# A change to a kernel

A Trainium2 kernel in Tile for eight cores. Each change is traced through the code before it is run; then its result is given, and at the end why.

## The inputs

From the reference program:

~~~python
kernel_name = 'mk_prb_d2_jaxref_r8_ee9512'
~~~

The reference program's inputs, by name, type and shape, before any split over the cores:

~~~text
L0_attn_x: bfloat16 [8, 512, 128]
L0_attn_kernel: bfloat16 [3, 16, 128, 64]
L0_attn_WO: bfloat16 [1, 1024, 128]
L0_ffn_W_r: bfloat16 [128, 128]
L0_ffn_W_k: bfloat16 [128, 128]
L0_ffn_W_v: bfloat16 [128, 128]
L0_ffn_mu_r: bfloat16 [128]
L0_ffn_mu_k: bfloat16 [128]
L1_attn_Wq: bfloat16 [256, 128]
L1_attn_Wk: bfloat16 [256, 128]
L1_attn_Wv: bfloat16 [128, 128]
L1_attn_Wo: bfloat16 [128, 128]
L1_attn_gamma: bfloat16 [16]
L1_attn_beta: bfloat16 [16]
L1_ffn_router_w: bfloat16 [8, 128]
L1_ffn_w1: bfloat16 [8, 128, 512]
L1_ffn_b1: bfloat16 [8, 512]
L1_ffn_w2: bfloat16 [8, 512, 128]
L1_ffn_b2: bfloat16 [8, 128]
~~~

## The kernel

This version passes the check below. Parts that the changes do not touch are left out, as marked.

~~~python
import concourse.bass as bass
import concourse.tile as tile
from concourse import mybir
from concourse.masks import make_identity
F32 = mybir.dt.float32
BF = mybir.dt.bfloat16
I32 = mybir.dt.int32
ALU = mybir.AluOpType
ACT = mybir.ActivationFunctionType
AX = mybir.AxisListType
ET = mybir.EngineType
S = 512
C = 128
H0 = 16
D0 = 64
E = 8
HID = 512
CAP = 129
ROUNDS = 7
# ... lines 20 to 23 left out
def kernel(tc, ins, outs):
    nc = tc.nc
    out = outs[0]
    x_in = ins["L0_attn_x"]
    V, A, T, G = nc.vector, nc.scalar, nc.tensor, nc.gpsimd
    with (
# ... lines 30 to 41 stand in the diff
            return ap.rearrange("p a b -> p (a b)")
        x_sb = cp.tile([128, 4, C], BF, name="x_sb")
        ker = ins["L0_attn_kernel"]
        wq = cp.tile([128, H0, D0], BF, name="wq")
        wk = cp.tile([128, H0, D0], BF, name="wk")
        wv = cp.tile([128, H0, D0], BF, name="wv")
# ... lines 48 to 51 left out
        nc.sync.dma_start(out=wk[:, 0:HG], in_=kv[1][:, 0:HG])
        nc.scalar.dma_start(out=wq[:, HG:], in_=kv[0][:, HG:])
        nc.sync.dma_start(out=wk[:, HG:], in_=kv[1][:, HG:])
        nc.sync.dma_start(out=wv[:, 0:8], in_=kv[2][:, 0:8])
        nc.sync.dma_start(out=wv[:, 8:16], in_=kv[2][:, 8:16])
        wsm = cp.tile([128, 3, C], BF, name="wsm")
# ... lines 58 to 67 stand in the diff
            nc.sync.dma_start(out=wo0[64 * hh:64 * hh + 64, :, :], in_=wo_v[hh])
        w1qk = cp.tile([128, 4, C], BF, name="w1qk")
        nc.sync.dma_start(out=w1qk[:, 0:2, :], in_=ins["L1_attn_Wq"].rearrange("(i p) c -> p i c", p=128))
        nc.sync.dma_start(out=w1qk[:, 2:4, :], in_=ins["L1_attn_Wk"].rearrange("(i p) c -> p i c", p=128))
        w1vo = cp.tile([128, 2, C], BF, name="w1vo")
        nc.sync.dma_start(out=w1vo[:, 0, :], in_=ins["L1_attn_Wv"][:, :])
        nc.sync.dma_start(out=w1vo[:, 1, :], in_=ins["L1_attn_Wo"][:, :])
        rw = cp.tile([E, C], BF, name="rw")
        nc.sync.dma_start(out=rw[:], in_=ins["L1_ffn_router_w"][:, :])
        w1 = cp.tile([128, E, HID], BF, name="w1")
        w1b = cp.tile([128, E, HID], BF, name="w1b")
        w1_v = ins["L1_ffn_w1"].rearrange("e d h -> d e h")
        nc.sync.dma_start(out=w1[:], in_=w1_v)
        nc.sync.dma_start(out=w1b[:], in_=w1_v[127:128].to_broadcast([128, E, HID]))
        w2 = cp.tile([128, E, 4, C], BF, name="w2")
        nc.sync.dma_start(out=w2[:], in_=ins["L1_ffn_w2"].rearrange("e (k p) d -> p e k d", p=128))
        b2p = cp.tile([128, C], BF, name="b2p")
        ms = tc.manual_schedule(engines={ET.PE, ET.Activation, ET.DVE, ET.Pool})
        ms.__enter__()
        ident = cp.tile([128, 128], BF, name="ident")
        make_identity(nc, ident[:])
        nhalf = cp.tile([128, 4], F32, name="nhalf")
        G.memset(nhalf[:], -0.5)
        onesf = cp.tile([128, 128], F32, name="onesf")
# ... lines 92 to 97 stand in the diff
        def sumsq(grp):
            hs = slice(0, HG) if grp == 0 else slice(HG, H0)
            n = (HG if grp == 0 else H0 - HG) * D0
            for i, w in enumerate([wq, wk]):
                junk = wp.tile([128, 1024], BF, name="junk", tag="junk")
                A.activation(out=junk[:, 0:n], in_=flat(w[:, hs]), func=ACT.Square, accum_out=ssq[:, grp, i:i + 1])
        def guard(grp):
            p = mm()
# ... lines 106 to 108 left out
        def both():
            V.tensor_tensor(out=safe[:, 2:3], in0=safe[:, 0:1], in1=safe[:, 1:2], op=ALU.mult)
        sumsq(0)
        def ln_stats(src, n):
            st = wp.tile([128, 4, 6], F32, name="st")
            mv = wp.tile([128, 4, 2], F32, name="mv")
# ... lines 115 to 118 left out
            ve = wp.tile([128, 4], F32, name="ve")
            V.tensor_scalar(out=ve[:, 0:n], in0=mv[:, 0:n, 1], scalar1=1e-5, scalar2=None, op0=ALU.add)
            rs = wp.tile([128, 4], F32, name="rs")
            G.tensor_tensor(out=rs[:, 0:n], in0=ve[:, 0:n], in1=nhalf[:, 0:n], op=ALU.pow)
            return mv, rs
        def ln_apply(src, n, mv, rs, xn):
            for t in range(n):
                V.tensor_scalar(out=xn[:, t, :], in0=src[t], scalar1=mv[:, t, 0:1], scalar2=rs[:, t:t + 1], op0=ALU.subtract, op1=ALU.mult)
        wqs = cp.tile([128, H0, D0], BF, name="wqs")
# ... lines 128 to 135 stand in the diff
        ln_apply(src0, 4, mv0, rs0, xn)
        sumsq(1)
        tp = mmb()
        for t in range(4):
            T.transpose(tp[:, 128 * t:128 * t + 128], xn[:, t, :], ident[:])
        V.tensor_copy(out=xnT[:, 2:2 + S], in_=tp[:])
        xcur = xnT[:, 2:2 + S]
        SC = 1.0 / (D0 * D0 * H0)
        v_sb = cp.tile([128, 4, H0, D0 + 1], BF, name="v_sb")
        G.memset(v_sb[:, :, :, D0:D0 + 1], 1.0)
# ... lines 146 to 169 stand in the diff
            scs[u] = []
            for c in range(2):
                sc = big()
                for w in range(2):
                    kt = 2 * c + w
                    for hh in range(2):
                        lo = 64 * hh
                        T.matmul(sc[:, hh, 256 * w:256 * w + 256], lhsT=kT[lo:lo + 64, j, 128 * kt:128 * kt + 128], rhs=qT[lo:lo + 64, j, 256 * half:256 * half + 256], start=True, stop=True)
                scs[u].append(sc)
        def expo(u):
            eT = wp.tile([128, 2, 2, 512], BF, name="eT", tag="eT", bufs=3)
            for c in range(2):
# ... lines 182 to 221 stand in the diff
        def fold_o():
            G.tensor_scalar(out=flat(wos[:]), in0=flat(wo0[:]), scalar1=safe[:, 2:3], scalar2=None, op0=ALU.mult)
        def pool_consts():
# ... lines 225 to 234 stand in the diff
            G.memset(v1[:, :, :, 8:9], 1.0)
            G.memset(b2p[:], 0.0)
            for e in range(E):
                nc.gpsimd.dma_start(out=b2p[16 * e:16 * e + 1, :], in_=ins["L1_ffn_b2"][e:e + 1, :])
# ... lines 239 to 254 stand in the diff
        om = cp.tile([128, 2], F32, name="om")
        mur, muk, gam, bet = (cols[:, i:i + 1] for i in range(4))
        def columns():
            for i in range(2):
                V.tensor_copy(out=grow[:, i], in_=rows[:, 2 * C + 16 * i:2 * C + 16 * i + 16].unsqueeze(1).to_broadcast([1, 8, 16]))
            p = mm()
            for i, r in enumerate([rows[:, 0:C], rows[:, C:2 * C], flat(grow[:, 0]), flat(grow[:, 1])]):
                T.matmul(p[:, i:i + 1], lhsT=r, rhs=ones1[:], start=True, stop=True)
            V.tensor_copy(out=cols[:], in_=p[:, 0:4])
            for o in range(2):
                V.tensor_scalar(out=gb[:, o, :], in0=cols[:, 2:4], scalar1=par[:, o:o + 1], scalar2=None, op0=ALU.mult)
            V.tensor_scalar(out=om[:], in0=cols[:, 0:2], scalar1=-1.0, scalar2=1.0, op0=ALU.mult, op1=ALU.add)
        wrT = cp.tile([128, 2, C], BF, name="wrT")
        wkT = cp.tile([128, 2, C], BF, name="wkT")
        wvT = cp.tile([128, C], BF, name="wvT")
        def ffn_weights():
            t_ = mmb()
            for i in range(3):
                T.transpose(t_[:, 128 * i:128 * i + 128], wsm[:, i, :], ident[:])
            for i, (mu, w) in enumerate([(mur, wrT), (muk, wkT)]):
                V.tensor_scalar(out=w[:, 0, :], in0=t_[:, 128 * i:128 * i + 128], scalar1=mu, scalar2=None, op0=ALU.mult)
                V.tensor_scalar(out=w[:, 1, :], in0=t_[:, 128 * i:128 * i + 128], scalar1=om[:, i:i + 1], scalar2=None, op0=ALU.mult)
            V.tensor_scalar(out=wvT[:], in0=t_[:, 256:384], scalar1=0.5, scalar2=None, op0=ALU.mult)
        th = cp.tile([128, 512], F32, name="th")
        kr = cp.tile([128, 512], BF, name="kr")
# ... lines 280 to 290 stand in the diff
            T.matmul(kp[:], lhsT=wkT[:, 1, :], rhs=xnT[:, 1:1 + S], start=False, stop=True)
            V.tensor_scalar(out=kr[:], in0=kp[:], scalar1=0.0, scalar2=None, op0=ALU.max)
            G.tensor_tensor(out=ka[:], in0=kr[:], in1=kr[:], op=ALU.mult)
        def ffn_v():
            vp = mm()
            for t in range(4):
                T.matmul(vp[:, 128 * t:128 * t + 128], lhsT=ka[:, 128 * t:128 * t + 128], rhs=wvT[:], start=True, stop=True)
            V.scalar_tensor_tensor(out=resid[:], in0=th[:], scalar=1.0, in1=vp[:], op0=ALU.add, op1=ALU.mult)
        w1qkT = cp.tile([128, 4 * C], BF, name="w1qkT")
        wvo = cp.tile([128, 264], BF, name="wvo")
        def l1_weights_a():
            p = mm()
            for i in range(4):
                T.matmul(p[:, 128 * i:128 * i + 128], lhsT=w1qk[:, i, :], rhs=cent[:], start=True, stop=True)
            V.tensor_copy(out=w1qkT[:], in_=p[:])
        def l1_weights_b():
            t_ = mmb()
            for i in range(2):
                T.transpose(t_[:, 128 * i:128 * i + 128], w1vo[:, i, :], ident[:])
            T.transpose(t_[:, 256:264], rw[:], ident[0:8, 0:8])
            V.tensor_copy(out=wvo[:], in_=t_[:, 0:264])
        flag = cp.tile([1, 1], I32, name="flag")
        def set_flag():
            V.tensor_scalar(out=flag[:], in0=safe[0:1, 2:3], scalar1=-1.0, scalar2=1.0, op0=ALU.mult, op1=ALU.add)
        def fallback(fv):
# ... lines 316 to 319 left out
            with tc.If(fv == 1, preferred_fallthrough_block=False):
                with tc.For_i(0, 8 * 128, 128) as woff, tc.For_i(0, S, 128) as toff:
# ... lines 322 to 337 left out
                    for hh in range(2):
# ... lines 339 to 352 left out
                        for kt in range(4):
                            T.matmul(a_[:, 0:65], lhsT=pT[:, 128 * kt:128 * kt + 128], rhs=vs[:, kt, 65 * hh:65 * hh + 65], start=(kt == 0), stop=(kt == 3))
                        rec = wp.tile([128, 1], F32, name="recs", bufs=1)
                        V.reciprocal(out=rec[:], in_=a_[:, 64:65])
                        V.tensor_scalar(out=aps_[:, lo_:lo_ + 64], in0=a_[:, 0:64], scalar1=rec[:], scalar2=None, op0=ALU.mult)
                    tp_ = mmb()
                    T.transpose(tp_[:, 0:128], aps_[:], ident[:])
                    aT = wp.tile([128, 128], BF, name="aT", bufs=1)
                    V.tensor_copy(out=aT[:], in_=tp_[:, 0:128])
                    p = mm()
                    T.matmul(p[:, 0:128], lhsT=aT[:], rhs=ws[:, 2, :], start=True, stop=True)
                    V.tensor_tensor(out=xrf[:, bass.ds(toff, 128)], in0=xrf[:, bass.ds(toff, 128)], in1=p[:, 0:128], op=ALU.add)
        x1 = cp.tile([128, 4, C], F32, name="x1")
        x2T = cp.tile([128, S], BF, name="x2T")
        x2o = cp.tile([128, S], BF, name="x2o")
        xn2 = cp.tile([128, 4, C], BF, name="xn2")
        pr = cp.tile([128, S], F32, name="pr")
        qn = cp.tile([128, 2, 2, S], BF, name="qn")
        kn = cp.tile([128, 2, S], BF, name="kn")
        yat = cp.tile([128, 4, 128], BF, name="yat")
        yT = cp.tile([128, S], BF, name="yT")
        hT = cp.tile([128, E, 4, S], BF, name="hT")
        lnst = {}
        def cs(h):
# ... lines 377 to 389 stand in the diff
        def l1_x2T(h):
            t_ = mmb()
            for t in range(2):
# ... lines 393 to 426 stand in the diff
            for t in range(2):
                T.matmul(p[:, t, :], lhsT=x2T[:, 256 * h + 128 * t:256 * h + 128 * t + 128], rhs=w1qkT[:], start=True, stop=True)
            sq = wp.tile([128, 2, 512], BF, name="sq", tag="sq")
            A.activation(out=sq[:], in_=p[:], func=ACT.Square, scale=0.25)
            qks[h] = (p, sq)
        def qk_stats(h):
            p, sq = qks[h]
            va = wp.tile([128, 64], F32, name="va")
            V.tensor_reduce(out=va[:], in_=sq[:].rearrange("p t (g f) -> p (t g) f", f=16), axis=AX.X, op=ALU.add)
            V.tensor_scalar(out=va[:], in0=va[:], scalar1=1e-5, scalar2=None, op0=ALU.add)
            yy = wp.tile([128, 64], F32, name="yy")
# ... lines 438 to 444 stand in the diff
                G.tensor_tensor(out=yy[:], in0=yy[:], in1=t1[:], op=ALU.mult)
            qks[h] = (p, yy)
        def qk_norm(h):
            p, yy = qks[h]
# ... lines 449 to 468 stand in the diff
                T.matmul(p[:, 128 * t:128 * t + 128], lhsT=x2T[:, 256 * h + 128 * t:256 * h + 128 * t + 128], rhs=wvo[:, 0:128], start=True, stop=True)
            V.tensor_copy(out=v1[:, 2 * h:2 * h + 2, :, 0:8], in_=p[:, 0:256].rearrange("p (t n d) -> p t n d", t=2, n=16))
        def expert(e, h):
            p = big()
            pv = p[:].rearrange("p a (b c) -> p (a b) c", b=2)
            for k in range(4):
                T.matmul(pv[:, k, :], lhsT=w1[:, e, 128 * k:128 * k + 128], rhs=x2o[:, cs(h)], start=True, stop=True)
            A.activation(out=hT[:, e, :, cs(h)], in_=pv, func=ACT.Gelu)
        sqs = {}
        def sqtile(h, hf, gp, kind):
            t0 = 2 * h
            if kind == "d":
                n, blocks = 256, [(0, t0, t0, 1), (128, t0 + 1, t0 + 1, 1)]
            elif kind == "l":
                n, blocks = 128, [(0, t0, t0 + 1, 1)]
            else:
                n, blocks = 256, [(0, kind, t0, 2)]
            p = big()
            for o in range(2):
                for col, st, q0, nq in blocks:
                    for w in range(2):
                        r0 = 32 * (2 * gp + w)
                        T.matmul(p[:, w, o * n + col:o * n + col + 128 * nq], lhsT=kn[r0:r0 + 32, hf, 128 * st:128 * st + 128], rhs=qn[r0:r0 + 32, hf, o, 128 * q0:128 * (q0 + nq)], start=True, stop=True)
            s_ = wp.tile([128, 2, 2, n], BF, name="s%s" % kind, tag="s%s" % kind)
            A.activation(out=s_[:].rearrange("p a b c -> p a (b c)"), in_=p[:, :, 0:2 * n], func=ACT.Square, scale=0.25)
            if kind == "d":
                sv = s_[:].rearrange("p a b (t c) -> p (a b t) c", c=128)
                G.affine_select(out=sv, in_=sv, pattern=[[0, 8], [1, 128]], compare_op=ALU.is_ge, fill=0.0, base=0, channel_multiplier=-1)
            sqs[h, hf, gp, kind] = s_
        def sqav(h, hf, gp, a):
            t0 = 2 * h
            d, l_ = sqs[h, hf, gp, "d"], sqs[h, hf, gp, "l"]
            for w in range(2):
                for o in range(2):
                    hd = 8 * hf + 2 * (2 * gp + w) + o
                    for t in range(2):
                        for st in range(t0 + t + 1):
                            if st < t0:
                                l = sqs[h, hf, gp, st][:, w, o, 128 * t:128 * t + 128]
                            elif st == t0 + t:
                                l = d[:, w, o, 128 * t:128 * t + 128]
                            else:
# ... lines 511 to 517 stand in the diff
            V.reciprocal(out=den[:], in_=den[:])
            V.tensor_tensor(out=yat[:, 2 * h:2 * h + 2].rearrange("p t (n d) -> p t n d", d=8), in0=a[:, :, :, 0:8], in1=den[:].unsqueeze(3).to_broadcast([128, 2, 16, 8]), op=ALU.mult)
            t_ = mmb()
            for t in range(2):
                T.transpose(t_[:, 128 * t:128 * t + 128], yat[:, 2 * h + t], ident[:])
            V.tensor_copy(out=yT[:, cs(h)], in_=t_[:, 0:256])
        lo = cp.tile([128, 1], F32, name="lo")
        thr = cp.tile([128, 1], F32, name="thr")
        cmpj = cp.tile([128, S], BF, name="cmpj")
        def search(r):
            if r == 0:
                V.memset(lo[:], 0.0)
                V.tensor_copy(out=thr[:], in_=jst[:, 0:1])
            cnt = wp.tile([128, 1], F32, name="cnt")
            V.tensor_scalar(out=cmpj[:], in0=pr[:], scalar1=thr[:], scalar2=0.0, op0=ALU.is_ge, op1=ALU.add, accum_out=cnt[:])
            ind = wp.tile([128, 1], BF, name="ind")
            V.tensor_scalar(out=ind[:], in0=cnt[:], scalar1=float(CAP) - 0.5, scalar2=None, op0=ALU.is_ge)
            n = mm()
            T.matmul(n[:, 0:1], lhsT=bdf, rhs=ind[:], start=True, stop=True)
            V.scalar_tensor_tensor(out=lo[:], in0=n[:, 0:1], scalar=float(17.0 ** -(r + 1)), in1=lo[:], op0=ALU.mult, op1=ALU.add)
            if r + 1 < ROUNDS:
                V.tensor_tensor(out=thr[:], in0=lo[:], in1=jst[:, r + 1:r + 2], op=ALU.add)
        gT = cp.tile([128, S], BF, name="gT")
        gt = cp.tile([128, 4, E], F32, name="gt")
        def gates():
            V.scalar_tensor_tensor(out=gT[:], in0=pr[:], scalar=lo[:], in1=pr[:], op0=ALU.is_ge, op1=ALU.mult)
            t_ = mmb()
            for t in range(4):
                T.transpose(t_[:, 128 * t:128 * t + 128], gT[:, 128 * t:128 * t + 128], ident[:])
            V.tensor_copy(out=gt[:], in_=t_[:].rearrange("p (t e j) -> p t e j", t=4, e=8)[:, :, :, 0])
        mine = cp.tile([128, 4, C], BF, name="mine")
        def attn_add(h):
            p = mm()
            for t in range(2):
                c0 = 256 * h + 128 * t
                T.matmul(p[:, 128 * t:128 * t + 128], lhsT=yT[:, c0:c0 + 128], rhs=wvo[:, 128:256], start=True, stop=False)
                T.matmul(p[:, 128 * t:128 * t + 128], lhsT=gT[:, c0:c0 + 128], rhs=b2p[:], start=False, stop=True)
            x1h = flat(x1[:, 2 * h:2 * h + 2])
            V.tensor_tensor(out=x1h, in0=p[:, 0:256], in1=x1h, op=ALU.add)
        def ypair(h, e0):
            p = big()
            for w in range(2):
                for t in range(2):
                    c0 = 256 * h + 128 * t
                    for k in range(4):
                        T.matmul(p[:, w, 128 * t:128 * t + 128], lhsT=hT[:, e0 + w, k, c0:c0 + 128], rhs=w2[:, e0 + w, k, :], start=(k == 0), stop=(k == 3))
            for w in range(2):
# ... lines 565 to 586 stand in the diff
            return lambda: projq(j)
# ... lines 588 to 696 stand in the diff
~~~

## The check

Each version is built for the chip and then run in the instruction-level simulator with its race detector on. The run must end, and the outputs must be finite and agree with the reference within bounds. A version can fail by a data race, a semaphore race, a deadlock, NaN or inf, wrong values, a read of memory that it has not written, or a refusal by the build. The simulator fills memory that was never written with NaN and refuses most reads of bytes that still belong to an earlier tile. Tile gives a tile its slot at its first write; tiles of one tag take their slots in the order in which the code first writes them, while other ready work may be reordered; a deadlock over slots is found when the kernel is built.

## Change 1, to the kernel above

~~~diff
--- before.py
+++ after.py
@@ -30,12 +30,12 @@
         tc.sbuf_pool(name="const", bufs=1) as cp,
         tc.sbuf_pool(name="work", bufs=2) as wp,
         tc.psum_pool(name="psA", bufs=3) as psA,
-        tc.psum_pool(name="psM", bufs=2) as psM,
+        tc.psum_pool(name="psM", bufs=1) as psM,
     ):
-        def mm():
-            return psM.tile([128, 512], F32, name="mm", tag="mm")
-        def mmb():
-            return psM.tile([128, 512], BF, name="mmb", tag="mm")
+        def mm(tag="y"):
+            return psM.tile([128, 512], F32, name="mm", tag=tag)
+        def mmb(tag="y"):
+            return psM.tile([128, 512], BF, name="mmb", tag=tag)
         def big():
             return psA.tile([128, 2, 512], F32, name="sc", tag="sc")
         def flat(ap):
@@ -58,10 +58,10 @@
         for i, n in enumerate(["L0_ffn_W_r", "L0_ffn_W_k", "L0_ffn_W_v"]):
             nc.sync.dma_start(out=wsm[:, i, :], in_=ins[n][:, :])
         rows = cp.tile([1, 2 * C + 32], BF, name="rows")
-        nc.sync.dma_start(out=rows[:, 0:C], in_=ins["L0_ffn_mu_r"][None, :])
-        nc.sync.dma_start(out=rows[:, C:2 * C], in_=ins["L0_ffn_mu_k"][None, :])
-        nc.sync.dma_start(out=rows[:, 2 * C:2 * C + 16], in_=ins["L1_attn_gamma"][None, :])
-        nc.sync.dma_start(out=rows[:, 2 * C + 16:2 * C + 32], in_=ins["L1_attn_beta"][None, :])
+        nc.gpsimd.dma_start(out=rows[:, 0:C], in_=ins["L0_ffn_mu_r"][None, :])
+        nc.gpsimd.dma_start(out=rows[:, C:2 * C], in_=ins["L0_ffn_mu_k"][None, :])
+        nc.gpsimd.dma_start(out=rows[:, 2 * C:2 * C + 16], in_=ins["L1_attn_gamma"][None, :])
+        nc.gpsimd.dma_start(out=rows[:, 2 * C + 16:2 * C + 32], in_=ins["L1_attn_beta"][None, :])
         wo0 = cp.tile([128, 8, C], BF, name="wo0")
         wo_v = ins["L0_attn_WO"][0].rearrange("(d j hh) m -> hh d j m", j=8, hh=2)
         for hh in range(2):
@@ -92,6 +92,21 @@
         G.memset(onesf[:], 1.0)
         xnT = cp.tile([128, S + 2], BF, name="xnT")
         G.memset(xnT[:, 0:2], 0.0)
+        ones1 = cp.tile([1, 1], BF, name="ones1")
+        identf = cp.tile([128, 128], F32, name="identf")
+        bd = cp.tile([128, 8, 16], BF, name="bd")
+        bdf = flat(bd[:])
+        cent = cp.tile([128, 128], BF, name="cent")
+        par = cp.tile([128, 2], F32, name="par")
+        wide = cp.tile([128, 8], F32, name="wide")
+        jst = cp.tile([128, ROUNDS], F32, name="jst")
+        jv = cp.tile([128, 1], F32, name="jv")
+        ii = cp.tile([128, 1], I32, name="ii")
+        m127 = cp.tile([128, 2], F32, name="m127")
+        G.memset(bd[:], 1.0)
+        G.affine_select(out=bd[:], in_=bd[:], pattern=[[-16, 8], [0, 16]], compare_op=ALU.is_ge, fill=0.0, base=0, channel_multiplier=1)
+        G.affine_select(out=bd[:], in_=bd[:], pattern=[[16, 8], [0, 16]], compare_op=ALU.is_ge, fill=0.0, base=15, channel_multiplier=-1)
+        G.iota(ii[:], pattern=[[0, 1]], base=0, channel_multiplier=1)
         ssq = cp.tile([128, 2, 2], F32, name="ssq")
         safe = cp.tile([128, 3], F32, name="safe")
         lim = -1.0 if FORCE_SAFE else 2.0 * GUARD * 65536.0 / 128.0
@@ -128,8 +143,19 @@
         def fold_q(grp, eng):
             hs = slice(0, HG) if grp == 0 else slice(HG, H0)
             eng.tensor_scalar(out=flat(wqs[:, hs]), in0=flat(wq[:, hs]), scalar1=safe[:, grp:grp + 1], scalar2=None, op0=ALU.mult)
+        def dve_consts():
+            V.scalar_tensor_tensor(out=cent[:], in0=bdf, scalar=-1.0 / 16, in1=ident[:], op0=ALU.mult, op1=ALU.add)
+            V.tensor_copy(out=wide[:], in_=bd[:, :, 0])
+            for o in range(2):
+                V.tensor_reduce(out=par[:, o:o + 1], in_=wide[:, o:8:2], axis=AX.X, op=ALU.add)
+            V.tensor_scalar(out=ii[:], in0=ii[:], scalar1=15, scalar2=None, op0=ALU.bitwise_and)
+            V.tensor_copy(out=jv[:], in_=ii[:])
+            V.tensor_scalar(out=jv[:], in0=jv[:], scalar1=1.0, scalar2=None, op0=ALU.add)
+            for r in range(ROUNDS):
+                V.tensor_scalar(out=jst[:, r:r + 1], in0=jv[:], scalar1=float(17.0 ** -(r + 1)), scalar2=None, op0=ALU.mult)
         src0 = [x_sb[:, t, :] for t in range(4)]
         mv0, rs0 = ln_stats(src0, 4)
+        dve_consts()
         guard(0)
         fold_q(0, V)
         xn = cp.tile([128, 4, C], BF, name="xn0")
@@ -146,24 +172,28 @@
         qT = cp.tile([128, 8, S], BF, name="qT")
         kT = cp.tile([128, 8, S], BF, name="kT")
         attnT = cp.tile([128, 8, S], BF, name="attnT")
+        pend = []
         def projq(j):
             p = mm()
             T.matmul(p[:], lhsT=flat(wqs[:, 2 * j:2 * j + 2, :]), rhs=xcur, start=True, stop=True)
-            V.tensor_copy(out=qT[:, j, :], in_=p[:])
+            pend.append(lambda: V.tensor_copy(out=qT[:, j, :], in_=p[:]))
         def projk(j):
             p = mm()
             T.matmul(p[:], lhsT=flat(wk[:, 2 * j:2 * j + 2, :]), rhs=xcur, start=True, stop=True)
-            (A.copy if j == 0 else V.tensor_copy)(out=kT[:, j, :], in_=p[:])
+            pend.append(lambda: (A.copy if j == 0 else V.tensor_copy)(out=kT[:, j, :], in_=p[:]))
+        def projv(kt):
+            p = mm()
+            T.matmul(p[:], lhsT=xnT[:, 2 + 128 * kt:2 + 128 * kt + 128], rhs=flat(wv[:, 8:16, :]), start=True, stop=True)
+            pend.append(lambda: V.tensor_copy(out=v_sb[:, kt, 8:16, 0:D0], in_=p[:].rearrange("p (a b) -> p a b", a=8)))
+        def copies():
+            while pend:
+                pend.pop(0)()
         def projv2(kt0, copy):
             p = big()
             for w in range(2):
                 T.matmul(p[:, w], lhsT=xnT[:, 2 + 128 * (kt0 + w):130 + 128 * (kt0 + w)], rhs=flat(wv[:, 0:8, :]), start=True, stop=True)
             copy(out=v_sb[:, kt0:kt0 + 2, 0:8, 0:D0], in_=p[:].rearrange("p t (a b) -> p t a b", a=8))
-        def projv(half, kt):
-            p = mm()
-            T.matmul(p[:], lhsT=xnT[:, 2 + 128 * kt:2 + 128 * kt + 128], rhs=flat(wv[:, 8 * half:8 * half + 8, :]), start=True, stop=True)
-            V.tensor_copy(out=v_sb[:, kt, 8 * half:8 * half + 8, 0:D0], in_=p[:].rearrange("p (a b) -> p a b", a=8))
-        units = [(j, h) for j in range(5) for h in range(2)] + [(j, 0) for j in range(5, 8)] + [(j, 1) for j in range(5, 8)]
+        units = [(j, h) for j in range(4) for h in range(2)] + [(j, 0) for j in range(4, 8)] + [(j, 1) for j in range(4, 8)]
         eTs, aps, scs = {}, {}, {}
         def score(u):
             j, half = units[u]
@@ -182,40 +212,35 @@
                 A.activation(out=eT[:, c], in_=scs[u][c][:], func=ACT.Exp, scale=SC)
             eTs[u] = eT
             del scs[u]
-        def av(u):
+        xt = {}
+        def av_pe(u):
             j, half = units[u]
             eT = eTs.pop(u)
-            a = mm()
+            a = mm("x")
+            xt[u] = a
             for hh in range(2):
                 for qt in range(2):
                     o = 65 * (2 * hh + qt)
                     for kt in range(4):
                         lo = 256 * (kt % 2) + 128 * qt
                         T.matmul(a[:, o:o + 65], lhsT=eT[:, kt // 2, hh, lo:lo + 128], rhs=v_sb[:, kt, 2 * j + hh, :], start=(kt == 0), stop=(kt == 3))
-            av4 = a[:, 0:260].rearrange("p (h q c) -> p h q c", h=2, q=2)
+        def av_norm(u):
+            av4 = xt[u][:, 0:260].rearrange("p (h q c) -> p h q c", h=2, q=2)
             rec = wp.tile([128, 2, 2], F32, name="rec", tag="rec")
             V.reciprocal(out=rec[:], in_=av4[:, :, :, D0])
             ap = wp.tile([128, 2, 2 * D0], BF, name="ap", tag="ap", bufs=3)
             V.tensor_tensor(out=ap[:].rearrange("p q (h d) -> p h q d", h=2), in0=av4[:, :, :, 0:D0], in1=rec[:].unsqueeze(3).to_broadcast([128, 2, 2, D0]), op=ALU.mult)
             aps[u] = ap
-        def tpo(u):
-            j, half = units[u]
+        tps = {}
+        def tp_pe(u, host=None):
             ap = aps.pop(u)
-            t_ = mmb()
+            t_ = xt[host][:, 384:512].bitcast(BF) if host is not None else mmb("y")[:, 0:256]
             for q in range(2):
                 T.transpose(t_[:, 128 * q:128 * q + 128], ap[:, q, :], ident[:])
-            V.tensor_copy(out=attnT[:, j, 256 * half:256 * half + 256], in_=t_[:, 0:256])
-        ones1 = cp.tile([1, 1], BF, name="ones1")
-        identf = cp.tile([128, 128], F32, name="identf")
-        bd = cp.tile([128, 8, 16], BF, name="bd")
-        bdf = flat(bd[:])
-        cent = cp.tile([128, 128], BF, name="cent")
-        par = cp.tile([128, 2], F32, name="par")
-        wide = cp.tile([128, 8], F32, name="wide")
-        jst = cp.tile([128, ROUNDS], F32, name="jst")
-        jv = cp.tile([128, 1], F32, name="jv")
-        ii = cp.tile([128, 1], I32, name="ii")
-        m127 = cp.tile([128, 2], F32, name="m127")
+            tps[u] = t_
+        def tp_copy(u):
+            j, half = units[u]
+            V.tensor_copy(out=attnT[:, j, 256 * half:256 * half + 256], in_=tps.pop(u))
         xr = cp.tile([128, 4, C], F32, name="xr")
         v1 = cp.tile([128, 4, 16, 9], BF, name="v1")
         wos = cp.tile([128, 8, C], BF, name="wos")
@@ -225,10 +250,6 @@
             G.memset(ones1[:], 1.0)
             G.tensor_copy(out=xr[:], in_=x_sb[:])
             make_identity(nc, identf[:])
-            G.memset(bd[:], 1.0)
-            G.affine_select(out=bd[:], in_=bd[:], pattern=[[-16, 8], [0, 16]], compare_op=ALU.is_ge, fill=0.0, base=0, channel_multiplier=1)
-            G.affine_select(out=bd[:], in_=bd[:], pattern=[[16, 8], [0, 16]], compare_op=ALU.is_ge, fill=0.0, base=15, channel_multiplier=-1)
-            G.iota(ii[:], pattern=[[0, 1]], base=0, channel_multiplier=1)
             G.memset(m127[:], 1.0)
             G.affine_select(out=m127[:, 0:1], in_=m127[:, 0:1], pattern=[[0, 1]], compare_op=ALU.is_ge, fill=0.0, base=126, channel_multiplier=-1)
             G.affine_select(out=m127[:, 1:2], in_=m127[:, 1:2], pattern=[[0, 1]], compare_op=ALU.is_ge, fill=0.0, base=-127, channel_multiplier=1)
@@ -239,16 +260,6 @@
             for e in range(E):
                 G.tensor_tensor(out=w1[:, e, :], in0=w1[:, e, :], in1=w1b[:, e, :], op=ALU.subtract)
             nc.gpsimd.dma_start(out=w1[127:128, :, :], in_=ins["L1_ffn_b1"][None, :, :])
-        def dve_consts():
-            V.scalar_tensor_tensor(out=cent[:], in0=bdf, scalar=-1.0 / 16, in1=ident[:], op0=ALU.mult, op1=ALU.add)
-            V.tensor_copy(out=wide[:], in_=bd[:, :, 0])
-            for o in range(2):
-                V.tensor_reduce(out=par[:, o:o + 1], in_=wide[:, o:8:2], axis=AX.X, op=ALU.add)
-            V.tensor_scalar(out=ii[:], in0=ii[:], scalar1=15, scalar2=None, op0=ALU.bitwise_and)
-            V.tensor_copy(out=jv[:], in_=ii[:])
-            V.tensor_scalar(out=jv[:], in0=jv[:], scalar1=1.0, scalar2=None, op0=ALU.add)
-            for r in range(ROUNDS):
-                V.tensor_scalar(out=jst[:, r:r + 1], in0=jv[:], scalar1=float(17.0 ** -(r + 1)), scalar2=None, op0=ALU.mult)
         cols = cp.tile([128, 4], F32, name="cols")
         grow = cp.tile([1, 2, 8, 16], BF, name="grow")
         gb = cp.tile([128, 2, 2], F32, name="gb")
@@ -280,11 +291,11 @@
         ka = cp.tile([128, 512], BF, name="ka")
         resid = cp.tile([128, 512], F32, name="resid")
         def ffn_r():
-            zp = mm()
+            zp = mm("y")
             for t in range(4):
                 T.matmul(zp[:, 128 * t:128 * t + 128], lhsT=xnT[:, 2 + 128 * t:130 + 128 * t], rhs=wrT[:, 0, :], start=True, stop=False)
                 T.matmul(zp[:, 128 * t:128 * t + 128], lhsT=xnT[:, 1 + 128 * t:129 + 128 * t], rhs=wrT[:, 1, :], start=False, stop=True)
-            A.activation(out=th[:], in_=zp[:], func=ACT.Tanh, scale=0.5)
+            pend.append(lambda: A.activation(out=th[:], in_=zp[:], func=ACT.Tanh, scale=0.5))
         def ffn_k():
             kp = mm()
             T.matmul(kp[:], lhsT=wkT[:, 0, :], rhs=xcur, start=True, stop=False)
@@ -377,13 +388,17 @@
             return slice(256 * h, 256 * h + 256)
         def base(h):
             G.tensor_tensor(out=flat(xr[:, 2 * h:2 * h + 2]), in0=resid[:, cs(h)], in1=flat(xr[:, 2 * h:2 * h + 2]), op=ALU.add)
-        def l1_wo(h):
-            op = mm()
+        wop = {}
+        def wo_mm(h, js):
+            if h not in wop:
+                wop[h] = [mm(g) for g in (("y",) if h == 0 else ("y",))][0]
+            op = wop[h]
             for t in range(2):
                 lo_ = 256 * h + 128 * t
-                for j in range(8):
+                for j in js:
                     T.matmul(op[:, 128 * t:128 * t + 128], lhsT=attnT[:, j, lo_:lo_ + 128], rhs=wos[:, j, :], start=(j == 0), stop=(j == 7))
-            V.tensor_tensor(out=flat(x1[:, 2 * h:2 * h + 2]), in0=flat(xr[:, 2 * h:2 * h + 2]), in1=op[:, 0:256], op=ALU.add)
+        def wo_add(h):
+            V.tensor_tensor(out=flat(x1[:, 2 * h:2 * h + 2]), in0=flat(xr[:, 2 * h:2 * h + 2]), in1=wop[h][:, 0:256], op=ALU.add)
             lnst[h] = ln_stats([x1[:, 2 * h + t, :] for t in range(2)], 2)
         def l1_norm(h):
             ln_apply([x1[:, 2 * h + t, :] for t in range(2)], 2, *lnst[h], xn2[:, 2 * h:2 * h + 2])
@@ -393,34 +408,37 @@
                 T.transpose(t_[:, 128 * t:128 * t + 128], xn2[:, 2 * h + t, :], ident[:])
             V.tensor_copy(out=x2T[:, cs(h)], in_=t_[:, 0:256])
             V.tensor_scalar(out=x2o[:, cs(h)], in0=t_[:, 0:256], scalar1=m127[:, 0:1], scalar2=m127[:, 1:2], op0=ALU.mult, op1=ALU.add)
-        lgs = {}
-        def l1_router(h):
+        lgs = []
+        def l1_router():
             lp = mm()
-            for t in range(2):
-                T.matmul(lp[:, 8 * t:8 * t + 8], lhsT=x2T[:, 256 * h + 128 * t:256 * h + 128 * t + 128], rhs=wvo[:, 256:264], start=True, stop=True)
-            lpv = lp[:, 0:16].rearrange("p (t e) -> p t e", t=2)
-            mx4 = wp.tile([128, 2], F32, name="mx4")
+            for t in range(4):
+                T.matmul(lp[:, 8 * t:8 * t + 8], lhsT=x2T[:, 128 * t:128 * t + 128], rhs=wvo[:, 256:264], start=True, stop=True)
+            lpv = lp[:, 0:32].rearrange("p (t e) -> p t e", t=4)
+            mx4 = wp.tile([128, 4], F32, name="mx4")
             V.tensor_reduce(out=mx4[:], in_=lpv, axis=AX.X, op=ALU.max)
-            lg = wp.tile([128, 2, E], F32, name="lg")
-            V.tensor_tensor(out=lg[:], in0=lpv, in1=mx4[:].unsqueeze(2).to_broadcast([128, 2, E]), op=ALU.subtract)
+            lg = wp.tile([128, 4, E], F32, name="lg")
+            V.tensor_tensor(out=lg[:], in0=lpv, in1=mx4[:].unsqueeze(2).to_broadcast([128, 4, E]), op=ALU.subtract)
             A.activation(out=lg[:], in_=lg[:], func=ACT.Tanh, scale=0.5)
-            lgs[h] = lg
-        def l1_router2(h):
-            lg = lgs[h]
-            rd = wp.tile([128, 2, E], F32, name="rd")
+            lgs.append(lg)
+        def l1_router2():
+            lg = lgs[0]
+            rd = wp.tile([128, 4, E], F32, name="rd")
             V.tensor_scalar(out=rd[:], in0=lg[:], scalar1=-1.0, scalar2=1.0, op0=ALU.mult, op1=ALU.add)
             V.reciprocal(out=rd[:], in_=rd[:])
             V.scalar_tensor_tensor(out=lg[:], in0=lg[:], scalar=1.0, in1=rd[:], op0=ALU.add, op1=ALU.mult)
-            sm = wp.tile([128, 2], F32, name="sm")
+            sm = wp.tile([128, 4], F32, name="sm")
             V.tensor_reduce(out=sm[:], in_=lg[:], axis=AX.X, op=ALU.add)
             V.reciprocal(out=sm[:], in_=sm[:])
-            prb = wp.tile([128, 2, E, 16], F32, name="prb")
-            for t in range(2):
-                V.tensor_scalar(out=prb[:, t], in0=lg[:, t].unsqueeze(2).to_broadcast([128, E, 16]), scalar1=sm[:, t:t + 1], scalar2=None, op0=ALU.mult)
-            pp = mm()
-            for t in range(2):
+            V.tensor_tensor(out=lg[:], in0=lg[:], in1=sm[:].unsqueeze(2).to_broadcast([128, 4, E]), op=ALU.mult)
+            prb = wp.tile([128, 4, E, 16], F32, name="prb")
+            V.tensor_copy(out=prb[:], in_=lg[:].unsqueeze(3).to_broadcast([128, 4, E, 16]))
+            lgs.append(prb)
+        def l1_router3():
+            prb = lgs[1]
+            pp = mm("x")
+            for t in range(4):
                 T.transpose(pp[:, 128 * t:128 * t + 128], flat(prb[:, t]), identf[:])
-            V.tensor_copy(out=pr[:, cs(h)], in_=pp[:, 0:256])
+            V.tensor_copy(out=pr[:], in_=pp[:])
         qks = {}
         def qk_proj(h):
             p = big()
@@ -438,7 +456,7 @@
             t1 = wp.tile([128, 64], F32, name="t1")
             V.tensor_scalar(out=t1[:].bitcast(I32), in0=va[:].bitcast(I32), scalar1=1, scalar2=None, op0=ALU.arith_shift_right)
             G.tensor_scalar(out=yy[:].bitcast(I32), in0=t1[:].bitcast(I32), scalar1=-1.0, scalar2=float(0x5F3759DF), op0=ALU.mult, op1=ALU.add)
-            for _ in range(3):
+            for _ in range(2):
                 G.tensor_tensor(out=t1[:], in0=yy[:], in1=yy[:], op=ALU.mult)
                 G.tensor_tensor(out=t1[:], in0=t1[:], in1=va[:], op=ALU.mult)
                 G.tensor_scalar(out=t1[:], in0=t1[:], scalar1=-0.5, scalar2=1.5, op0=ALU.mult, op1=ALU.add)
@@ -449,20 +467,19 @@
             qk = wp.tile([128, 2, 512], BF, name="qk", tag="qk")
             V.tensor_tensor(out=qk[:].rearrange("p t (g f) -> p (t g) f", f=16), in0=p[:].rearrange("p t (g f) -> p (t g) f", f=16), in1=yy[:].unsqueeze(2).to_broadcast([128, 64, 16]), op=ALU.mult)
             qks[h] = qk
-        def qk_out(h):
+        def qk_out(h, z):
             qk = qks[h]
-            for z in range(2):
-                t_ = mmb()
-                tv = t_[:].rearrange("p (i t c) -> p i t c", i=2, t=2)
-                for i in range(2):
-                    for t in range(2):
-                        T.transpose(tv[:, i, t, :], qk[:, t, 256 * z + 128 * i:256 * z + 128 * i + 128], ident[:])
-                tf = t_[:].rearrange("p (i c) -> p i c", i=2)
-                if z == 0:
-                    for o in range(2):
-                        V.tensor_scalar(out=qn[:, :, o, cs(h)], in0=tf, scalar1=gb[:, o, 0:1], scalar2=gb[:, o, 1:2], op0=ALU.mult, op1=ALU.add)
-                else:
-                    V.tensor_scalar(out=kn[:, :, cs(h)], in0=tf, scalar1=gam, scalar2=bet, op0=ALU.mult, op1=ALU.add)
+            t_ = mmb()
+            tv = t_[:].rearrange("p (i t c) -> p i t c", i=2, t=2)
+            for i in range(2):
+                for t in range(2):
+                    T.transpose(tv[:, i, t, :], qk[:, t, 256 * z + 128 * i:256 * z + 128 * i + 128], ident[:])
+            tf = t_[:].rearrange("p (i c) -> p i c", i=2)
+            if z == 0:
+                for o in range(2):
+                    V.tensor_scalar(out=qn[:, :, o, cs(h)], in0=tf, scalar1=gb[:, o, 0:1], scalar2=gb[:, o, 1:2], op0=ALU.mult, op1=ALU.add)
+            else:
+                V.tensor_scalar(out=kn[:, :, cs(h)], in0=tf, scalar1=gam, scalar2=bet, op0=ALU.mult, op1=ALU.add)
         def l1_v(h):
             p = mm()
             for t in range(2):
@@ -511,7 +528,7 @@
                                 l = l_[:, w, o, :]
                             T.matmul(a[:, t, hd, :], lhsT=l, rhs=v1[:, st, hd, :], start=(st == 0), stop=(st == t0 + t))
         def avtile():
-            return mm()[:, 0:288].rearrange("p (t n c) -> p t n c", t=2, n=16)
+            return mm("x")[:, 0:288].rearrange("p (t n c) -> p t n c", t=2, n=16)
         def l1_attn_out(h, a):
             den = wp.tile([128, 2, 16], F32, name="den")
             V.tensor_scalar(out=den[:], in0=a[:, :, :, 8], scalar1=1e-5, scalar2=None, op0=ALU.add)
@@ -565,22 +582,27 @@
                 for t in range(2):
                     dst = mine if e0 + w == E - 1 else x1
                     V.scalar_tensor_tensor(out=dst[:, 2 * h + t, :], in0=p[:, w, 128 * t:128 * t + 128], scalar=gt[:, 2 * h + t, e0 + w:e0 + w + 1], in1=x1[:, 2 * h + t, :], op0=ALU.mult, op1=ALU.add)
-        def gather(h, eng):
-            every = cp.tile([128, 8, 2 * C], BF, name="every%d" % h)
+        def gather(t0, n, eng):
+            every = cp.tile([128, 8, n * C], BF, name="every%d" % t0)
             with tc.collective(replica_groups=[list(range(8))], shared_outs=[every[:]], sems=1) as cc:
                 (recv,) = cc.sems
-                cc.remote_dma_broadcast_einops(every[:], flat(mine[:, 2 * h:2 * h + 2]), remote_sem=recv, repeat="R p f -> S p R f")
+                cc.remote_dma_broadcast_einops(every[:], flat(mine[:, t0:t0 + n]), remote_sem=recv, repeat="R p f -> S p R f")
                 cc.wait_inc(recv, 16, acquire=[every[:]])
             ov = out.rearrange("r (t p) c -> p r t c", p=128)
-            for r in range(8):
-                eng(r).dma_start(out=ov[:, r, 2 * h:2 * h + 2], in_=every[:, r, :].rearrange("p (t c) -> p t c", t=2))
+            for r in range(0, 8, 2):
+                for t in range(n):
+                    eng(r).dma_start(out=ov[:, r:r + 2, t0 + t], in_=every[:, r:r + 2, 128 * t:128 * t + 128])
         projq(0)
-        projk(0)
+        copies()
+        p = mm("x")
+        T.matmul(p[:], lhsT=flat(wk[:, 0:2, :]), rhs=xcur, start=True, stop=True)
+        A.copy(out=kT[:, 0, :], in_=p[:])
         projv2(0, A.copy)
         projv2(2, V.tensor_copy)
         score(0)
         guard(1)
         both()
+        set_flag()
         fold_q(1, G)
         pool_consts()
         def q(j):
@@ -588,109 +610,132 @@
         def k(j):
             return lambda: projk(j)
         def v(kt):
-            return lambda: projv(1, kt)
+            return lambda: projv(kt)
         fills = {
             0: ([q(1)], [k(1)]),
-            1: ([q(2)], []),
-            2: ([k(2)], [v(0)]),
-            3: ([q(3)], []),
-            4: ([k(3)], [v(1)]),
-            5: ([q(4)], [v(2)]),
-            6: ([k(4)], [v(3)]),
-            7: ([q(5)], [k(5)]),
-            8: ([q(6)], []),
-            9: ([k(6)], [q(7)]),
-            10: ([k(7)], [fold_o, dve_consts]),
-            11: ([], [set_flag, columns, ffn_weights]),
-            12: ([], [ffn_k, ffn_r, l1_weights_a]),
-            13: ([], [ffn_v, l1_weights_b]),
-            14: ([], [lambda: l1_wo(0)]),
-            15: ([lambda: l1_norm(0)], [lambda: l1_x2T(0)]),
+            1: ([q(2)], [v(0)]),
+            2: ([k(2)], []),
+            3: ([q(3)], [v(1)]),
+            4: ([k(3)], [q(4)]),
+            5: ([k(4)], [v(2)]),
+            6: ([q(5)], [k(5)]),
+            7: ([q(6)], [k(6)]),
+            8: ([v(3)], [q(7)]),
+            9: ([k(7)], []),
+            10: ([columns], [fold_o]),
+            11: ([ffn_weights], [l1_weights_a]),
+            12: ([], [ffn_r]),
+            13: ([ffn_k], []),
+            14: ([l1_weights_b], []),
+            15: ([], []),
         }
         for u in range(16):
-            if u == 12:
+            if u == 10:
                 fv = nc.values_load(flag[0:1, 0:1], min_val=0, max_val=1)
                 fallback(fv)
-            if u == 14:
+            expo(u)
+            if u == 13:
+                ffn_v()
                 base(0)
                 base(1)
-            expo(u)
-            if u >= 2:
-                tpo(u - 2)
+            if u == 15:
+                l1_norm(0)
             if u >= 1:
-                av(u - 1)
+                av_pe(u - 1)
+            if u == 14:
+                wo_mm(0, range(8))
             for f in fills[u][0]:
                 f()
+            if u >= 2:
+                tp_pe(u - 2, u - 1)
+            if u == 15:
+                l1_x2T(0)
             if u + 1 < 16:
                 score(u + 1)
+            if u >= 1:
+                av_norm(u - 1)
+            copies()
+            if u >= 2:
+                tp_copy(u - 2)
+            if u == 14:
+                wo_add(0)
             for f in fills[u][1]:
                 f()
-        av(15)
-        tpo(14)
+            copies()
         expert(0, 0)
-        tpo(15)
-        l1_wo(1)
+        av_pe(15)
+        tp_pe(14, 15)
+        av_norm(15)
+        tp_copy(14)
         expert(1, 0)
+        tp_pe(15)
+        tp_copy(15)
+        wo_mm(1, range(8))
+        wo_add(1)
+        expert(2, 0)
         qk_proj(0)
+        expert(3, 0)
+        l1_v(0)
+        qk_stats(0)
+        expert(4, 0)
         l1_norm(1)
         l1_x2T(1)
-        qk_stats(0)
-        l1_router(0)
-        l1_router(1)
-        expert(2, 0)
+        expert(5, 0)
+        l1_router()
+        l1_router2()
+        expert(6, 0)
+        qk_norm(0)
+        l1_router3()
+        expert(7, 0)
+        search(0)
         qk_proj(1)
-        l1_router2(0)
-        l1_router2(1)
-        expert(3, 0)
-        search(0)
-        qk_norm(0)
-        expert(4, 0)
+        qk_out(0, 0)
         search(1)
-        qk_stats(1)
-        qk_out(0)
-        l1_v(0)
-        expert(5, 0)
-        search(2)
-        expert(6, 0)
-        qk_norm(1)
-        expert(7, 0)
-        search(3)
-        qk_out(1)
-        l1_v(1)
+        qk_out(0, 1)
         blocks = [(hf, gp) for hf in range(2) for gp in range(2)]
         a = avtile()
+        mid = {0: [lambda: search(2)], 1: [lambda: qk_stats(1), lambda: search(3)], 2: [lambda: l1_v(1)], 3: [lambda: search(4), lambda: qk_norm(1)]}
         for i, b in enumerate(blocks):
             for kind in ["d", "l"]:
                 sqtile(0, *b, kind)
             if i > 0:
                 sqav(0, *blocks[i - 1], a)
-            if 4 + i < ROUNDS:
-                search(4 + i)
-        for kind in ["d", 0, 1, "l"]:
-            sqtile(1, *blocks[0], kind)
+            for f in mid[i]:
+                f()
+        expert(0, 1)
+        qk_out(1, 0)
+        expert(1, 1)
+        qk_out(1, 1)
         sqav(0, *blocks[3], a)
         l1_attn_out(0, a)
-        gates()
+        search(5)
+        expert(2, 1)
         a = avtile()
-        ys = {0: [], 1: [lambda: attn_add(0), lambda: ypair(0, 0)], 2: [lambda: ypair(0, 2)], 3: [lambda: ypair(0, 4)]}
+        ys = {
+            0: [lambda: search(6)],
+            1: [gates, lambda: attn_add(0), lambda: ypair(0, 0)],
+            2: [lambda: ypair(0, 2), lambda: ypair(0, 4)],
+            3: [lambda: ypair(0, 6), lambda: ypair(1, 0)],
+        }
         for i, b in enumerate(blocks):
+            for kind in ["d", 0, 1, "l"]:
+                sqtile(1, *b, kind)
             if i > 0:
-                for kind in ["d", 0, 1, "l"]:
-                    sqtile(1, *b, kind)
                 sqav(1, *blocks[i - 1], a)
             for f in ys[i]:
                 f()
-        expert(0, 1)
-        expert(1, 1)
+        expert(3, 1)
         sqav(1, *blocks[3], a)
+        expert(4, 1)
+        gather(0, 2, lambda r: nc.sync)
         l1_attn_out(1, a)
-        ypair(0, 6)
-        gather(0, lambda r: nc.sync)
         attn_add(1)
-        for e in range(2, E, 2):
-            expert(e, 1)
-            expert(e + 1, 1)
-            ypair(1, e - 2)
+        ypair(1, 2)
+        expert(5, 1)
+        expert(6, 1)
+        ypair(1, 4)
+        expert(7, 1)
         ypair(1, 6)
-        gather(1, lambda r: nc.sync if r % 2 == 0 else nc.scalar)
+        gather(2, 1, lambda r: nc.sync)
+        gather(3, 1, lambda r: nc.scalar if r % 4 else nc.sync)
         ms.__exit__(None, None, None)
~~~

### Trace

1. Hunks in order.
 - Pools: `psM` goes from bufs=2 with one tag to bufs=1 with tags "y" and "x".
 - The four `rows` loads move to the gpsimd queue.
 - `bd`, `ii` and related constants move up, and `dve_consts` moves ahead of `guard(0)`.
 - `projq`, `projk` and `projv` defer their copies into `pend`; `units` is regrouped.
 - `av` splits into `av_pe` and `av_norm`. `tpo` splits into `tp_pe` and `tp_copy`, with an optional host tile.
 - `ffn_r` defers its Tanh.
 - `l1_wo` splits into `wo_mm` and `wo_add`.
 - The router handles four tiles at once; Newton steps go from 3 to 2; `qk_out` takes z; `avtile` uses "x"; `gather` takes t0 and n.
 - The main schedule is rewritten.

2. PSUM space. `psA` has 3 buffers of [128, 2, 512] F32, 4 KiB per partition each, so 6 banks. Tags "y" and "x" take one bank each. The sum is 8 of 8 banks, so it fits. Each of "y" and "x" now has exactly one slot.

3. Moved constants. `dve_consts` reads `bdf`, `ident`, `bd` and `ii`. All are written by Pool lines earlier in the code (`G.memset(bd[:], 1.0)`, two `affine_select`, `G.iota`, `make_identity`). `columns` at u=10 reads `ones1` from `pool_consts`, `par` from `dve_consts` and `rows` from DMA, each traced earlier. `set_flag` follows `both()`, which writes `safe[:, 2:3]`. Sound.

4. Transposes in the host tile. `xt[host][:, 384:512].bitcast(BF)` is 128 F32 words, or 256 bf16 columns; AV output uses columns 0 to 259. Could the transposes destroy the AV sums? The Trainium skill's PSUM page says that clearing has_written touches bits, not data, and no AV accumulation remains open by then. DVE reads come after the PE writes in code order, and Tile serialises a same-bank pair of two engines within a tile. Each run of 128 columns is even and 4-byte aligned. The values survive.

5. Slot "x", by hand. At u=1, `av_pe(0)` waits for `A.copy` of kT[:,0]. At u=2, `av_pe(1)` waits for `av_norm(0)`, traced at the end of u=1. `tp_pe(0, 1)` writes into tile 1, and `tp_copy(0)` reads it before `av_pe(2)` at u=3. At the tail, `av_pe(15)`, `tp_pe(14, 15)`, `av_norm(15)`, `tp_copy(14)` follow the same pattern. No cycle.

6. Slot "y" through the deferred copies. At u=0, `q(1)` writes y, `copies()` empties it, then `k(1)` writes y and the final `copies()` empties it. At u=8, `v(3)` is copied before `q(7)`. At u=12, `ffn_r` leaves a Tanh in `pend`, drained by the last `copies()` of that trip. There is at most one pending tile each time, and its reader is traced before the next y writer.

7. Trip u=13. The code runs `expo(13)`, then `if u == 13: ffn_v()`, then `base(0)` and `base(1)`, then `av_pe(12)`, and only then `fills[13][0]`, which is `[ffn_k]`. `ffn_v` uses `lhsT=ka[:, 128 * t:128 * t + 128]`. Who writes `ka`? The visible writer is `G.tensor_tensor(out=ka[:], in0=kr[:], in1=kr[:], op=ALU.mult)` inside `ffn_k`. `fills[12]` holds only `ffn_r`, so that write comes after the read. This is a read of an unwritten tile. Nor can waiting serve it: `ka` depends on the `kp` matmul, which stands behind `ffn_v` on PE.

8. Trip u=14, slot "y". The order is `av_pe(13)`, `wo_mm(0, range(8))`, `l1_weights_b`, `tp_pe(12, 13)`, `score(15)`, `av_norm(13)`, `copies()`, `tp_copy(12)`, `wo_add(0)`. Are attnT inputs ready? Units 0 to 7 and 8 to 11 cover half 0, and `tp_copy(11)` ran at u=13, so they are.
 `wo_mm` takes the only y slot through `mm(g)` with g "y". Its sole reader is `wo_add`, with `in1=wop[h][:, 0:256]`.
 Between them, `l1_weights_b` calls `mmb()`, also "y". Its first transpose needs the slot released, hence `wo_add` on DVE. Its own `V.tensor_copy(out=wvo[:], in_=t_[:, 0:264])` comes before `wo_add` in DVE order.

9. Can DVE pass the `wvo` copy and run `wo_add` first? `tc.manual_schedule(engines={ET.PE, ET.Activation, ET.DVE, ET.Pool})` names DVE and PE, so these engines keep the written order. The cycle is:
 - the transposes wait for release of the y slot;
 - release waits for `wo_add(0)`;
 - `wo_add(0)` stands behind the `wvo` copy on DVE;
 - the copy waits for the transposes.
 `av_norm(13)` and `tp_copy(12)` are held there too. With one slot nothing breaks this. The earlier bufs=2 form would have offered a second slot.

10. Remaining places. `wo_mm(1)` is followed at once by `wo_add(1)`. `l1_router3` releases "x" before the first `avtile`, and `l1_attn_out(0, a)` reads that tile before the second. `search`, `gates`, `qk_out` and `attn_add` use y with their readers directly behind. `gather` 2 and 3 follow `ypair(1, 6)`, which writes `mine`. No further fault appears.

11. Weighing. Two faults do not depend on timing. The slot cycle at u=14 is a build-time finding, before the simulator could read `ka`. The `ka` read at u=13 is earlier in the code. If the build stalls on it because `ka` has no slot, that is again a cycle through PE; if the build lets it pass, the u=14 cycle follows. Only an explicit refusal of the unwritten read would show G first. The forecast is therefore a deadlock found by the build, with the unwritten read of `ka` as runner-up.

Verdict before the run: it deadlocks (chance of passing: 2 in 100).

### Result

The version deadlocked.

~~~text
concourse.bass_interp.DeadlockException: Deadlock detected!
Tile mmb_1062 (needed by I-1063, InstMatmult from kernel.py::320) is waiting for a slot of tag 'y' of pool 'psM' (bufs=1); all of that tag's slots are held by mm_1045.
If the tiles on a line above must be live at the same time, raise bufs= for their tag or give some of them another tag.
Core 0, ins I-1064, InstMatmult from kernel.py::320 deadlocked waiting for instruction I-1063, InstMatmult from kernel.py::320 to start in instruction I-1064
Core 0, ins I-1065, InstMatmult from kernel.py::321 deadlocked waiting for instruction I-1063, InstMatmult from kernel.py::320 to start in instruction I-1065
Core 0, ins I-1065, InstMatmult from kernel.py::321 deadlocked waiting for instruction I-1064, InstMatmult from kernel.py::320 to start in instruction I-1065
Core 0, ins I-1066, InstTensorCopy from kernel.py::322 deadlocked waiting for instruction I-1063, InstMatmult from kernel.py::320 to complete in instruction I-1066
Core 0, ins I-1066, InstTensorCopy from kernel.py::322 deadlocked waiting for instruction I-1065, InstMatmult from kernel.py::321 to complete in instruction I-1066
Core 0, ins I-1066, InstTensorCopy from kernel.py::322 deadlocked waiting for instruction I-1064, InstMatmult from kernel.py::320 to complete in instruction I-1066
Core 0, ins I-1067, InstMatmult from kernel.py::239 deadlocked waiting for instruction I-1065, InstMatmult from kernel.py::321 to start in instruction I-1067
Core 0, ins I-1068, InstMatmult from kernel.py::239 deadlocked waiting for instruction I-1067, InstMatmult from kernel.py::239 to start in instruction I-1068
Core 0, ins I-1070, InstMatmult from kernel.py::207 deadlocked waiting for instruction I-1068, InstMatmult from kernel.py::239 to start in instruction I-1070
Core 0, ins I-1071, InstMatmult from kernel.py::207 deadlocked waiting for instruction I-1070, InstMatmult fro
~~~

## Trying a fix

Steps 8 and 9 hold: mm_1045 is the `wo_mm(0)` tile, mmb_1062 that of `l1_weights_b`; I-1063 and I-1064 (320) and I-1065 (321) are its transposes, I-1066 (322) its `wvo` copy. The message is cut at line 207. Step 7's early `ka` read is mended too.

~~~diff
--- before.py
+++ after.py
@@ -625,7 +625,7 @@
             10: ([columns], [fold_o]),
             11: ([ffn_weights], [l1_weights_a]),
-            12: ([], [ffn_r]),
-            13: ([ffn_k], []),
-            14: ([l1_weights_b], []),
+            12: ([ffn_k], [ffn_r]),
+            13: ([l1_weights_b], []),
+            14: ([], []),
             15: ([], []),
         }
~~~

At trip 14 nothing asks for "y" between `wo_mm(0)` and `wo_add(0)`. `ffn_k` now has `wkT` from trip 11 and writes `ka` before `ffn_v`; each earlier "y" tile gets its reader before the next. PSUM stays at 8 banks. Remaining risks are the left-out fallback lines under one "y" slot, two Newton steps against the bounds, and races among three gathers instead of two. Chance of passing: 82 in 100.

The patched version passed the check.

The run confirms that the build orders every instruction and that the values hold in the simulator; the patched version was not run on a chip. The patch cures the slot cycle and keeps the rest of the change. It gives up `l1_weights_b` as filler between `wo_mm(0)` and `wo_add(0)` at trip 14. Moving `ffn_k` puts the write of `ka` before its read, but no run tested that move alone. The check found no other fault; the left-out fallback lines cannot be traced here.

## Why change 1 failed

The rule that decides the case is Tile's: a tile keeps its slot until its last access, and under `tc.manual_schedule` a reader on a listed engine cannot pass an earlier instruction of the region on that engine. Before the change, `l1_wo` issued its add directly after its matmuls, so no other first write to the tag stood between them.

The second fault falls under the check's own rule: a version can fail by a read of memory that it has not written, as by this matmul's read of `ka`, and nothing later in the code can supply the value. Before the change, `ffn_k` filled trip 12 and `ffn_v` trip 13.

On a chip. The build stops while the instructions are being ordered, so no program exists and nothing reaches a chip.

The trace in hindsight. The forecast was right, and steps 8 and 9 decided it. `wo_add`, which closes the cycle, is not in the printed part of the message and follows from the code.

One claim is false, in step 9: "The earlier bufs=2 form would have offered a second slot". With one tag of two slots, this order still fills both: the `av_pe(13)` tile, read later by `av_norm(13)`, and the `wo_mm` tile.

Step 7 found a second fault in the code, the read of `ka` before `ffn_k` writes it. No run shows its effect, since the build stopped at the slot cycle. Step 11 left open how the build treats that read; the later holder from trip 14 shows that ordering got past it. The patched version has `ffn_k` at trip 12 and `ffn_v` at 13.

To carry over. When a change splits a matmul from the instruction that frees its PSUM tile count the tiles of that tag that are live between the two against its slots. Where a first write there finds no free slot, check whether the freeing instruction stands behind that write or its reader, by the order of an engine or by a dependency.
